# A change to a kernel

A Trainium2 kernel in raw Bass. Each change is traced through the code before it is run; then its result is given, and at the end why.

## The inputs

The reference program's inputs, by name, type and shape:

~~~text
L0_attn_x: float32 [16, 512, 256]
L0_attn_Wq: float32 [256, 256]
L0_attn_bq: float32 [256]
L0_attn_Wk: float32 [256, 256]
L0_attn_bk: float32 [256]
L0_attn_Wv: float32 [256, 256]
L0_attn_bv: float32 [256]
L0_attn_Wf: float32 [256, 256]
L0_attn_bf: float32 [256]
L0_ffn_router_w: float32 [256, 16]
L0_ffn_wg_r: float32 [16, 256, 64]
L0_ffn_wu_r: float32 [16, 256, 64]
L0_ffn_wd_r: float32 [16, 64, 256]
L0_ffn_wg_s: float32 [2, 256, 128]
L0_ffn_wu_s: float32 [2, 256, 128]
L0_ffn_wd_s: float32 [2, 128, 256]
~~~

## The kernel

This version passes the check below. Parts that the changes do not touch are left out, as marked.

~~~python
from contextlib import ExitStack
import concourse.bass as bass
from concourse import mybir
F32 = mybir.dt.float32
F32R = mybir.dt.float32r
BF16 = mybir.dt.bfloat16
F16 = mybir.dt.float16
I32 = mybir.dt.int32
ALU = mybir.AluOpType
ACT = mybir.ActivationFunctionType
X = mybir.AxisListType.X
P = 128
B, S, D = 16, 512, 256
H, HD = 16, 16
NT = S // P
ND = D // P
E = 16
ME, MS = 64, 128
NSH = 2
GH = 4
NG = H // GH
UNITS = 10
SETS = ((0, 4), (4, 8), (8, 10))
HB = P // HD
PARTS = 3
ROWS_S = 6 * HD + 3
ROWS_P = ROWS_S + 2
QB = (0, 0, 0, 1, 1, 2)
KB = (0, 1, 2, 0, 1, 0)
EPS = 1e-5
BIG = 1e30
VR = 32
VW = HD + 1
GROUPS = (((0, 6), (6, 16)), ((0, 12), (12, 16)))
RT = 256
N_BIAS = 6
N_ONES = 3
def group_of(l, b):
    for g, (b0, b1) in enumerate(GROUPS[l]):
        if b0 <= b < b1:
            return g
def group_size(l, g):
    return GROUPS[l][g][1] - GROUPS[l][g][0]
CAP = max(group_size(l, g) for l in range(2) for g in range(len(GROUPS[l]))) * S + RT
SPARE = E * CAP
ALL_GROUPS = tuple((l, g) for l in range(2) for g in range(len(GROUPS[l])))
def n_tiles(l, g):
    return group_size(l, g) * S * 2 // RT + E - 1
class Book:
    def __init__(self):
        self.events = {}
        self.final = False
class Signal:
    def __init__(self, ctx, nc, book, name, unit=1):
        self.sem = ctx.enter_context(nc.semaphore(name))
        self.name, self.unit, self.book = name, unit, book
        if not book.final:
            book.events[name] = {}
        self.events = book.events[name]
        self.value = 0
    def step(self, *key):
        self.value += self.unit
        if not self.book.final:
            assert key not in self.events, (self.name, key)
            self.events[key] = self.value
        assert self.events[key] == self.value, (self.name, key)
        return self.sem, self.unit
    def at(self, *key):
        return self.sem, self.events[key] if self.book.final else 1
NAMES = ("PE", "ACT", "DVE", "POOL", "SP")
NORMS = ("moments", "centre", "norm", "transpose")
LAYERED = ("logits", "route", "rank", "position", "gate", "up", "split", "down", "put", "gather", "combine")
BANKS = {"row": 3, "score": 2, "out": 1, "fill": 3, "wide": 6}
EARLY = range(2, min(6, GROUPS[0][0][1]))
def many_tiles(l, g):
    return (l, g) in (ALL_GROUPS[0], ALL_GROUPS[-1])
def first_buffer(b):
    return b if b in EARLY else b % 2
def norm_buffer(kind, l, b):
    return 1 if kind == "att" else first_buffer(b) if l == 0 else 0
def act_buffer(kind, l, b):
    return 0 if kind == "att" else 1 if l else b % 3 if b < GROUPS[0][0][1] else b % 2
LAST_BORROWED = max(b for b in range(GROUPS[0][0][1]) if b % 3 == 2)
def y_buffer(l, b):
    return b % 5 if l == 1 else 0
class Plan:
    def __init__(self):
        self.queues = {n: {} for n in NAMES}
        self.size = {}
        self.order = {n: [] for n in NAMES}
        self.before, self.bank, self.index = {}, {}, {}
        self.known = set()
    def part(self, at, engine, cost, piece, needs=(), takes=(), lag=0.2):
        name, *of = piece
        line = (name, *of[:2]) if name in NORMS else (name, of[0]) if name in LAYERED else name
        self.queues[engine].setdefault(line, []).append(
            (at, len(self.known), (piece, engine), cost, lag, needs, takes))
        self.known.add((piece, engine))
    def homes(self, kind):
        if kind.startswith("bank/"):
            return list(range(8))
        return list(range(self.size.get(kind, 1)))
    def run(self):
# ... lines 104 to 112 left out
        now, events, self.end = 0.0, [], 0.0
        def finished(freed):
            return all(key in done and done[key][0] <= now for key in freed)
        def place(kind, got):
# ... lines 117 to 185 left out
    def limit(self, use):
        return BANKS[use]
    def started(self, key, now, cost):
        pass
def set_of(u):
    return next(c for c, (u0, u1) in enumerate(SETS) if u0 <= u < u1)
def schedule():
    plan = Plan()
    plan.size.update(x_ffn=2, x_early=len(EARLY), x_att=3, y_tail=4, wide_x=4, wide_w=6, v=2, p0=1, p1=1, p2=1, pair=2, o_raw=1, t_x=3, t_w=3, t_xt=2, t_h=2,
                     t_y=3)
    def part(at, engine, cost, piece, *needs, **more):
        plan.part(at, engine, cost, piece, needs, **more)
    def bank(use, key, *freed):
        return "bank/" + use, key, freed
    def moments_and_norm(at, kind, l, b, ready):
        moments, centre, norm = ((name, kind, l, b) for name in ("moments", "centre", "norm"))
        buffer = norm_buffer(kind, l, b)
        freed = [(("transpose", kind, l, b, d), "PE") for d in range(ND)]
        if kind == "ffn":
            freed.append((("position", l, b), "POOL landed"))
        part(at, "DVE", 2.15, moments, ready, takes=[("mom_" + kind, ("mom", kind, l, b), [(norm, "ACT")])])
        part(at + 0.01, "POOL", 1.05, moments, (moments, "DVE"))
        part(at + 0.02, "DVE", 0.2, centre, (moments, "POOL"))
        part(at + 0.02, "ACT", 2.07, norm, (centre, "DVE"),
             takes=[(f"xn{buffer}", ("xn", kind, l, b), freed)])
    def fill(kind, l, b):
        return "wide" if kind == "ffn" and (l == 0 and b < GROUPS[0][0][1] or l == 1 and b == B - 1) else "fill"
    def transposes(at, kind, l, b, ready):
        used = [(("up", l, b, NSH - 1), "PE")] if kind == "ffn" else \
            [(("qk", b, 1, w), "PE") for w in range(2)] + [(("v", b, 1), "PE")]
        for d in range(ND):
            piece = "transpose", kind, l, b, d
            takes = [bank(fill(kind, l, b), ("xt", kind, l, b, d), (piece, "DVE"))]
            if d == 0:
                takes.append((f"act{act_buffer(kind, l, b)}", ("act", kind, l, b), used))
            part(at, "PE", 0.6, piece, ready, takes=takes, lag=0.3)
            part(at, "ACT", 0.6, piece, (piece, "PE"))
            part(at, "DVE", 0.69, piece, (piece, "ACT"))
    def split(kind, l, b):
        return [(("transpose", kind, l, b, d), "DVE") for d in range(ND)]
    def routing(at, l, b):
        logits, route, rank, position = ((name, l, b) for name in ("logits", "route", "rank", "position"))
# ... lines 228 to 235 left out
        part(at[2], "ACT", 0.45, rank, (route, "DVE"))
        part(at[2], "DVE", 1.05, rank, (rank, "ACT"))
        part(at[3], "DVE", 1.15, position, (rank, "PE"))
        part(at[3], "POOL", 9.8, position, (position, "DVE"), lag=2.5)
    def shared(at, l, b):
        for j in range(NSH):
            gate, up, halves = (("gate", l, b, j), ("up", l, b, j), ("split", l, b, j))
            t = at[j]
            part(t, "PE", 1.5, gate, *split("ffn", l, b), takes=[
                bank(fill("ffn", l, b), gate, (gate, "DVE"))], lag=0.3)
            part(t, "ACT", 0.6, gate, (gate, "PE"), takes=[("th", ("th", l, b, j), [(gate, "DVE")])])
            part(t, "DVE", 0.69, gate, (gate, "ACT"),
                 takes=[("h", ("h", l, b, j), [(halves, "ACT"), (halves, "POOL")])])
            part(t + 0.01, "PE", 1.5, up, (gate, "PE"), takes=[bank(fill("ffn", l, b), up, (up, "DVE"))], lag=0.3)
            part(t + 0.01, "DVE", 0.69, up, (up, "PE"), (gate, "DVE"))
            part(at[2 + j], "ACT", 0.63, halves, (up, "DVE"), takes=[
                (f"hs{j}", ("hs", l, b, j), [(("down", l, b, 1), "PE")])])
            part(at[2 + j], "POOL", 1.28, halves, (halves, "ACT"))
        for half in range(2):
            down = "down", l, b, half
            part(at[4 + half], "PE", 1.65, down, *[(("split", l, b, j), "POOL") for j in range(NSH)],
                 takes=[bank(fill("ffn", l, b), ("y", l, b, half), (down, "DVE"))], lag=0.3)
            part(at[4 + half], "DVE", 0.69, down, (down, "PE"))
        part(at[6], "SP", 0.4, ("put", l, b), *[(("down", l, b, half), "DVE") for half in range(2)], lag=3.7)
    def tile(at, l, g, j, pace=1.0):
        x, weights, flip, hidden, made, put = (
            (name, l, g, j) for name in ("tile x", "tile weights", "tile transpose", "tile hidden", "tile out",
                                         "tile put"))
        sent = [(("position", l, b), "POOL") for b in range(*GROUPS[l][g])]
        fills = [(("fill", l, g), "SP")] + ([(("fill", l, g), "ACT")] if many_tiles(l, g) else [])
        last = [(("values", B - 1, NG - 1, 2), "PE")] if (l, g) == ALL_GROUPS[-1] else \
            [(("attention weights",), "DVE")] if (l, g) == ALL_GROUPS[0] else []
        part(at - 2.5, "SP", 0.8, x, *fills, *sent, *last,
             takes=[("wide_x" if many_tiles(l, g) else "t_x", ("t_x", l, g, j), [(flip, "PE")])], lag=4.5)
        part(at - (4.0 if many_tiles(l, g) else 2.5), "SP", 0.9, weights, (("table", l, g), "DVE"),
             (("expert weights",), "SP"), *last,
             takes=[("wide_w" if many_tiles(l, g) else "t_w", ("t_w", l, g, j), [(made, "PE")])], lag=4.5)
        fill = "wide" if many_tiles(l, g) else "fill"
        part(at, "PE", 0.65, flip, (x, "SP"), takes=[
            bank(fill, ("tx", l, g, j), (flip, "ACT")), ("t_xt", ("t_xt", l, g, j), [(hidden, "PE")])], lag=0.3)
        part(at, "ACT", 0.58, flip, (flip, "PE"))
        part(at + 0.6 * pace, "PE", 1.1, hidden, (flip, "ACT"), (weights, "SP"), takes=[
            bank(fill, ("tgu", l, g, j), (hidden, "DVE")), ("t_h", ("t_h", l, g, j), [(made, "PE")])], lag=0.3)
        part(at + 0.6 * pace, "ACT", 0.38, hidden, (hidden, "PE"),
             takes=[("t_th", ("t_th", l, g, j), [(hidden, "DVE")])])
        part(at + 0.6 * pace, "DVE", 0.98, hidden, (hidden, "ACT"))
        part(at + 1.0 * pace, "PE", 0.65, made, (hidden, "DVE"), takes=[
            bank(fill, ("ty", l, g, j, t), (made, "ACT")) for t in range(2)], lag=0.3)
        if many_tiles(l, g):
            part(at + 1.0 * pace, "ACT", 1.5, made, (made, "PE"),
                 takes=[("t_y", ("t_y", l, g, j), [(made, "ACT landed")])], lag=3.5)
        else:
            part(at + 1.0 * pace, "ACT", 0.8, made, (made, "PE"),
                 takes=[("t_y", ("t_y", l, g, j), [(put, "SP landed")])])
            part(at + 2.0 * pace, "SP", 0.57, put, (made, "ACT"), lag=3.0)
    def gathering(at, l, b):
        g = group_of(l, b)
        made = [(("tile out", l, g, j), "ACT landed") if many_tiles(l, g) else (("tile put", l, g, j), "SP landed")
                for j in range(n_tiles(l, g))]
        gather, combine = ("gather", l, b), ("combine", l, b)
        part(at - 1.0, "DVE", 1.15, gather, (("table", l, g), "DVE"), (("position", l, b), "POOL landed"))
        tail = y_buffer(l, b) > 0
        needs = [(("score", B - 1, NG - 1, UNITS - 1), "PE")] if tail else []
        if (l, b) == (0, 0):
            needs = [(("up", 0, LAST_BORROWED, NSH - 1), "PE")]
        part(at, "POOL", 9.8, gather, (gather, "DVE"), *made, *needs, takes=[
            ("y_tail" if tail else "y_tok", ("y_tok", l, b), [(combine, "DVE")])], lag=2.5)
        if l == 0:
            part(at, "SP", 0.45, gather, (("put", 0, b), "SP"),
                 takes=[("x_att", ("x_att", b), [(("put", 1, b), "SP landed")])], lag=3.7)
        else:
            part(at, "SP", 0.45, gather, (("put", 1, b), "SP"),
                 takes=[("x_ffn", ("x_ffn", 1, b), [(("out", b), "SP landed")])], lag=3.7)
        part(at + 0.5, "DVE", 3.5, combine, (gather, "POOL"), (gather, "SP"))
    part(-1.0, "SP", 8.0, ("expert weights",), lag=12.0)
    part(20.2, "ACT", 4.3, ("attention weights",))
    part(20.2, "DVE", 4.3, ("attention weights",), (("attention weights",), "ACT"))
    part(20.3, "PE", 1.0, ("bias",), (("attention weights",), "DVE"), takes=[
        bank("fill", ("bias",), (("bias",), "DVE"))], lag=0.3)
    part(20.3, "DVE", 0.45, ("bias",), (("bias",), "PE"))
    part(8 * GROUPS[0][0][1], "SP", 2.0, ("stack rows",), *[(("put", 0, b), "SP landed") for b in EARLY],
         *[(("position", 0, b), "POOL landed") for b in EARLY], lag=4.0)
    def feed_forward(g, begin, step, tiles_from, pace):
        b0, b1 = GROUPS[0][g]
        scale = min(1.0, step / 8)
        for b in range(b0, b1):
            t = begin + step * (b - b0)
            part(t - 6.3 if b > 1 else b - 9, "SP", 0.4, ("load", b),
                 takes=[("x_early" if b in EARLY else "x_ffn", ("x_ffn", 0, b), [(("put", 0, b), "SP landed")])],
                 lag=3.8)
            moments_and_norm(t, "ffn", 0, b, (("load", b), "SP"))
            transposes(t + 2.0 * scale, "ffn", 0, b, (("norm", "ffn", 0, b), "ACT"))
            routing([t + scale * x for x in (3.0, 4.0, 5.5, 7.0)], 0, b)
            shared([t + scale * x for x in (4.5, 6.0, 5.6, 7.1, 8.0, 8.8, 9.5)], 0, b)
        sort(tiles_from - 3.2, 0, g)
        for j in range(n_tiles(0, g)):
            tile(tiles_from + pace * j, 0, g, j)
    def sort(at, l, g):
        part(at, "DVE", 2.7, ("table", l, g), *[(("position", l, b), "DVE") for b in range(*GROUPS[l][g])])
        n = ALL_GROUPS.index((l, g))
        old = [(("fill", *ALL_GROUPS[n - 1]), "SP")] if n else []
        if many_tiles(l, g):
            part(at + 0.1, "SP", 10.4, ("fill", l, g), (("table", l, g), "DVE"), *old, lag=4.0)
            part(at + 0.1, "ACT", 10.4, ("fill", l, g), (("table", l, g), "DVE"), *old, lag=4.0)
        else:
            part(at + 0.1, "SP", 20.8, ("fill", l, g), (("table", l, g), "DVE"), *old, lag=4.0)
# ... lines 342 to 398 left out
        for m, at in ((0, 9.3), (1, 16.3)):
# ... lines 400 to 427 left out
    for g in range(len(GROUPS[1])):
        t = start + 16 * GROUPS[1][g][1] + 13.4
        sort(t, 1, g)
        pace = max(1.0, (start + 16 * B - t) / n_tiles(1, g))
        for j in range(n_tiles(1, g)):
            tile(t + 3.9 + pace * j, 1, g, j)
        for b in range(*GROUPS[1][g]):
            at = t + 3.9 + pace * n_tiles(1, g) + 2 + 0.6 * (b - GROUPS[1][g][0])
            if not many_tiles(1, g):
                at = max(at, start + 16 * (B + 1) + 12.6 + 0.1 * b)
            gathering(at, 1, b)
            part(at + 1.1, "SP", 0.4, ("out", b), (("combine", 1, b), "DVE"), lag=3.7)
    plan.run()
    return plan
def build(nc, book, plan, a, out):
    ctx = ExitStack()
    with ctx:
        def sb(name, shape, dt=F32):
            return ctx.enter_context(nc.sbuf_tensor(name, shape, dt))
        def signal(name, unit=1):
            return Signal(ctx, nc, book, name, unit)
        before, order, index = plan.before, plan.order, plan.index
        bank = [ctx.enter_context(nc.psum_tensor(f"bank{i}", [P, 512], F32)) for i in range(8)]
        def psum(*key):
            return bank[plan.bank[key]]
        x_store = nc.dram_tensor("x_store", (B, S, D), F32).ap()
        sorted_x = {(l, g): nc.dram_tensor(f"sorted_x{l}{g}", (SPARE + RT, D), F32).ap()
                    for l, g in ALL_GROUPS}
        sorted_y = {(l, g): nc.dram_tensor(f"sorted_y{l}{g}", (n_tiles(l, g) * RT, D), F32).ap()
                    for l, g in ALL_GROUPS}
        expert_w = nc.dram_tensor("expert_w", (E, P, ND * P + D), F32).ap()
        o_store = nc.dram_tensor("o_store", (B, NG, P, S), F32).ap()
# ... lines 460 to 467 left out
        xn = [sb(f"xn{i}", [P, NT, D]) for i in range(2)]
        y_tok = sb("y_tok", [P, 2, NT, D])
# ... lines 470 to 506 left out
        placed = sb("placed", [P, 2, NT, E])
        top = sb("top", [P, 8, NT])
        e_top = sb("e_top", [P, 2, NT])
        base = {(l, g, i): sb(f"base{l}{g}{i}", [P, E]) for l, g in ALL_GROUPS for i in range(2)}
        position = sb("position", [P, B, 2, NT], I32)
        share = sb("share", [P, B, 2, NT])
        count = sb("count", [P, 4, E])
# ... lines 514 to 548 left out
        norm_step, act_lo, route_step, place_step, table_step = (signal(n) for n in (
            "norm_step", "act_lo", "route_step", "place_step", "table_step"))
        find_step, h_step, x_new, combined, qk_step, bias_step = (signal(n) for n in (
            "find_step", "h_step", "x_new", "combined", "qk_step", "bias_step"))
# ... lines 553 to 557 left out
        x_put = {(l, i): signal(f"x_put{l}{i}", 16) for l, n in ((0, 6), (1, 3)) for i in range(n)}
        x_got = {(l, i): signal(f"x_got{l}{i}", 16) for l in range(2) for i in range(3 if l == 0 else 2)}
        out_put = [signal(f"out_put{i}", 16) for i in range(2)]
        sent = [signal(f"sent{i}", 16) for i in range(6)]
        filled, filled_act = signal("filled", 16), signal("filled_act", 16)
        gathered = [signal(f"gathered{i}", 16) for i in range(5)]
        tx_in = [signal(f"tx_in{i}", 16) for i in range(7)]
        tw_in = [signal(f"tw_in{i}", 16) for i in range(9)]
        ty_put_sp, ty_put_act = ([signal(f"ty_put_{n}{i}", 16) for i in range(3)] for n in ("sp", "act"))
# ... lines 567 to 570 left out
        def sem(name):
            return ctx.enter_context(nc.semaphore(name))
# ... lines 573 to 583 left out
        def att_dst(c, w, k):
            ap = w_attn[:, c, w, k, :]
            return ap.rearrange("p (m d h) -> p m h d", m=ND, h=HB) if w < 2 else \
                ap.rearrange("p (m h d) -> p m h d", m=ND, h=HB)
        def att_src(w, k):
            return raw_attn[:, w, k, :].rearrange("p (m h d) -> p m h d", m=ND, h=HB)
        tail_y = [y_tok[:, :, :, :]] + [
            t.bitcast(F32)[:, 2048 * i:2048 * (i + 1)].rearrange("p (k t d) -> p k t d", k=2, t=NT)
            for t in (q_flat, k_flat) for i in range(2)]
        for flat, of in ((q_flat, x_ffn), (k_flat, xn)):
            of += [flat.bitcast(F32)[:, NT * D * i:NT * D * (i + 1)].rearrange("p (t d) -> p t d", d=D)
                   for i in range(4)]
        def x_of(kind, l, b):
            return x_att[b % 3] if kind == "att" or l == 1 else x_ffn[first_buffer(b)]
        def x_home(l, g, j):
            return index["t_x", l, g, j] + (3 if many_tiles(l, g) else 0)
        def w_home(l, g, j):
            return index["t_w", l, g, j] + (3 if many_tiles(l, g) else 0)
        def ty_put(l, g, j):
            return (ty_put_act if many_tiles(l, g) else ty_put_sp)[index["t_y", l, g, j]]
        def put_rows(l, g, j):
            return sorted_y[l, g][RT * j:RT * j + RT].rearrange("(i p) d -> p i d", p=P)
        def sent_all(l, g):
            return {norm_buffer("ffn", l, b): b for b in range(*GROUPS[l][g])}.items()
        def forward(h):
            return h < H // 2
        def keys(h, qt):
            return (0, P * (qt + 1)) if forward(h) else (P * qt, S)
        def tile_of(g, hh, r):
            kt = r if forward(GH * g) else NT - 1 - r
            q0, q1 = (P * kt, S) if forward(GH * g) else (0, P * (kt + 1))
            unit = (hh, GH + hh, 2 * GH + hh // 2, GH + hh)[r]
            col = (0, 0, 256 * (hh % 2), 384)[r]
            return kt, unit, col, q0, q1
        def unit_tiles(g, u):
            return [(hh, r) for hh in range(GH) for r in range(NT) if tile_of(g, hh, r)[1] == u]
        def row_col(g, hh, r):
            return tile_of(g, hh, r)[2] if forward(GH * g) or r % 2 == 0 else 0 if r == 3 else P
        def row_tile(g, hh, r):
            return NT - 1 - r if forward(GH * g) else r
        def p_of(u):
            c = set_of(u)
            return p_buf[c][:, u - SETS[c][0], :]
        block = ctx.enter_context(nc.Block())
        @block.sync
        def _(sp):
# ... lines 630 to 633 left out
            def rows(t, row):
                return t[bass.ds(row, RT), :].rearrange("(i p) d -> p i d", p=P)
            def early_or_late(l, g):
                if (l, g) == ALL_GROUPS[0]:
                    sp.wait_ge(*w_lo.at("attn", 3 * ND - 1))
                elif (l, g) == ALL_GROUPS[-1]:
                    sp.wait_ge(*o_full.at(B - 1, NG - 1, 2))
            def do(name, *of):
# ... lines 642 to 660 left out
                elif name == "stack rows":
                    for b in EARLY:
                        sp.wait_ge(*x_put[0, b].at(b))
                        sp.wait_ge(*sent[b].at(0, b, 2 * NT - 1))
                        for d in range(ND):
                            sp.wait_ge(*xt_full.at("ffn", 0, b, d))
                    sp.dma_start(q_stack[6 * HD:ROWS_S, :, :], a["q_rows"]).then_inc(aug_in, 16)
# ... lines 668 to 675 left out
                elif name == "tile x":
                    l, g, j = of
                    i = x_home(l, g, j)
                    if j == 0:
                        sp.wait_ge(*table_step.at(l, g, "row"))
                        sp.wait_ge(*filled.at(l, g, E - 2 if many_tiles(l, g) else E - 1))
                        if many_tiles(l, g):
                            sp.wait_ge(*filled_act.at(l, g, E - 1))
                        early_or_late(l, g)
                        if (l, g) == (0, 0):
                            sp.wait_ge(spare_in, 16 * len(ALL_GROUPS))
                        for i_sent, b in sent_all(l, g):
                            sp.wait_ge(*sent[i_sent].at(l, b, 2 * NT - 1))
                    if before["t_x", l, g, j]:
                        sp.wait_ge(*tx_full.at(*before["t_x", l, g, j][1:]))
                    row = sp.value_load(tile_i[l, g][j:j + 1, 1:2])
                    sp.dma_start(t_x[i][:, :, :], rows(sorted_x[l, g], row)).then_inc(*tx_in[i].step(*of))
                elif name == "tile weights":
                    l, g, j = of
# ... lines 695 to 781 left out
        def _(pe):
            tenant = {}
            def take(key, freed, *freed_key):
                i = plan.bank[key]
                if i in tenant:
                    old, old_key = tenant[i]
                    pe.wait_ge(*old.at(*old_key))
                tenant[i] = freed, freed_key
                return bank[i]
            def product(dst, left, right, first, last):
                pe.matmul(dst, left(0), right(0), start=first, stop=False, skip_group_check=True)
                pe.matmul(dst, left(0), right(1), start=False, stop=False, skip_group_check=True)
                return pe.matmul(dst, left(1), right(0), start=False, stop=last, skip_group_check=True)
            def act_ready(*key):
                pe.wait_ge(*act_hi.at(*key, ND - 1))
                pe.wait_ge(*act_lo.at(*key, ND - 1))
            def token_product(ps, half, src, w):
                for i in range(2):
                    t = 2 * half + i
                    for d in range(ND):
                        ins = product(ps[:, D * i:D * i + D], lambda c: src[:, c, d, P * t:P * t + P],
                                      lambda c: w_attn[:, c, w, d, :], i == 0 and d == 0, d == ND - 1)
                return ins
# ... lines 805 to 1011 left out
        def _(act):
            def do(name, *of):
                if name == "transpose":
                    kind, l, b, d = of
                    act.wait_ge(*xt_full.at(*of))
                    if d == 0 and before["act", kind, l, b]:
                        _, old_kind, old_l, old = before["act", kind, l, b]
                        if old_kind == "ffn":
                            act.wait_ge(*up_full.at(old_l, old, NSH - 1))
                        else:
                            for w in range(2):
# ... lines 1023 to 1049 left out
                elif name == "norm":
# ... lines 1051 to 1053 left out
                    if before["xn", kind, l, b]:
                        _, old_kind, old_l, old = before["xn", kind, l, b]
                        for d in range(ND):
                            act.wait_ge(*xt_full.at(old_kind, old_l, old, d))
                        if old_kind == "ffn":
                            act.wait_ge(*sent[norm_buffer(old_kind, old_l, old)].at(old_l, old, 2 * NT - 1))
                    for t in range(NT):
                        act.activation(to[:, t, :], x[:, t, :], ACT.Identity, bias=offset[kind][:, t:t + 1],
                                       scale=rstd[kind][:, t:t + 1]).then_inc(*normal.step(kind, l, b, t))
# ... lines 1063 to 1157 left out
            act.wait_ge(set_done, 4)
            act.activation(w_route[:, :, 0:E], raw_route, ACT.Copy).then_inc(*w_hi.step("route"))
            for i, (what, w) in enumerate((("gate", w_gate), ("up", w_up), ("down", w_down))):
                act.activation(w[:, 0, :, :].rearrange("p k n -> p (k n)"), raw_shared[:, i, :], ACT.Copy
# ... lines 1162 to 1165 left out
        def _(dve):
# ... lines 1167 to 1198 left out
            def centre(kind, l, b):
                dve.wait_ge(*rstd_done.at(kind, l, b))
                dve.wait_ge(*norm_step.at(kind, l, b, "mean"))
                dve.scalar_tensor_tensor(offset[kind][:, :], mean[kind][:, :], -1.0, rstd[kind][:, :], ALU.mult,
                                         ALU.mult).then_inc(*norm_step.step(kind, l, b, "offset"))
            def rest_free(*who):
                if before["rest", *who]:
                    dve.wait_ge(*qk_third.at(*before["rest", *who][2:]))
            def wide(i):
                return top[:, i, :].unsqueeze(2).broadcast_to((P, NT, E))
            def choose(l, b):
                def done(name, ins):
                    ins.then_inc(*route_step.step(l, b, name))
                    dve.wait_ge(*route_step.at(l, b, name))
# ... lines 1213 to 1231 left out
                def done(name, ins):
                    ins.then_inc(*route_step.step(l, b, name))
                    dve.wait_ge(*route_step.at(l, b, name))
# ... lines 1235 to 1244 left out
            def place(l, b):
                newest["placed"] = l, b
                def done(name, ins):
                    ins.then_inc(*place_step.step(l, b, name))
                    dve.wait_ge(*place_step.at(l, b, name))
                g = group_of(l, b)
                n = b - GROUPS[l][g][0]
# ... lines 1252 to 1254 left out
                if n:
                    dve.wait_ge(*place_step.at(l, b - 1, "base"))
                done("rank", dve.tensor_tensor(ranked[:, :, :], ps[:, 0:NT * E].rearrange("p (t e) -> p t e", e=E),
                                               old.unsqueeze(1).broadcast_to((P, NT, E)), ALU.add))
                dve.tensor_tensor(base[l, g, (n + 1) % 2][:, :], ps[:, NT * E:NT * E + E], old, ALU.add
                                  ).then_inc(*place_step.step(l, b, "base"))
                for k in range(2):
                    done(("mine", k), dve.tensor_tensor(placed[:, k], chosen[:, k], ranked[:, :, :], ALU.mult))
                with nc.allow_low_precision(reason="a sum of one whole number and zeros"):
                    dve.tensor_reduce(position[:, b], placed[:, :, :, :], X, ALU.add
                                      ).then_inc(*place_step.step(l, b, "position"))
            def table(l, g):
                def done(name, ins):
                    ins.then_inc(*table_step.step(l, g, name))
                    dve.wait_ge(*table_step.at(l, g, name))
                n = group_size(l, g)
                now = base[l, g, n % 2][:, :]
                n_of, tiles, end, past = (count[:, i, :] for i in range(4))
                dve.wait_ge(*place_step.at(l, GROUPS[l][g][1] - 1, "base"))
                if (l, g) != (0, 0):
                    old = ALL_GROUPS[ALL_GROUPS.index((l, g)) - 1]
                    dve.wait_ge(*filled.at(*old, E - 2 if many_tiles(*old) else E - 1))
                    if many_tiles(*old):
                        dve.wait_ge(*filled_act.at(*old, E - 1))
# ... lines 1279 to 1293 left out
            def find(l, b):
                def done(name, ins):
                    ins.then_inc(*find_step.step(l, b, name))
                    dve.wait_ge(*find_step.at(l, b, name))
                g = group_of(l, b)
                at = position[:, b].rearrange("p k t -> p (k t)")
                dve.wait_ge(*place_step.at(*newest["placed"], "position"))
                dve.wait_ge(*sent[norm_buffer("ffn", l, b)].at(l, b, 2 * NT - 1))
                dve.wait_ge(*table_step.at(l, g, "row"))
                done("past", dve.scalar_tensor_tensor(
                    beyond[:, :, :], at.unsqueeze(2).broadcast_to((P, 2 * NT, E)), -float(CAP),
# ... lines 1305 to 1308 left out
                done("rows", dve.tensor_reduce(beyond_rows[:, :], beyond[:, :, :], X, ALU.add))
                dve.tensor_tensor(at, at, beyond_rows[:, :], ALU.subtract).then_inc(*find_step.step(l, b, "at"))
            def maximum(b, g, u):
                dve.wait_ge(*row_full.at(b, g, u))
# ... lines 1313 to 1328 left out
            def do(name, *of):
# ... lines 1330 to 1354 left out
                    dve.scalar_tensor_tensor(h_buf[:, :], th_buf[:, :], 1.0, psum("gate", *of)[:, :], ALU.add,
                                             ALU.mult).then_inc(*h_step.step(*of, "g"))
# ... lines 1357 to 1359 left out
                    dve.tensor_tensor(h_buf[:, :], psum("up", *of)[:, :], h_buf[:, :], ALU.mult
                                      ).then_inc(*h_step.step(*of, "u"))
# ... lines 1362 to 1384 left out
                elif name == "combine":
                    l, b = of
                    x = x_att[b % 3] if l == 0 else x_ffn[b % 2]
                    y = tail_y[y_buffer(l, b)]
                    dve.wait_ge(*x_got[l, b % (3 - l)].at(b))
                    dve.wait_ge(*gathered[y_buffer(l, b)].at(l, b, 2 * NT - 1))
                    dve.wait_ge(*route_step.at(l, b, "share"))
                    for k in range(2):
                        for t in range(NT):
# ... lines 1394 to 1456 left out
            dve.wait_ge(const_in, 32)
            dve.wait_ge(*w_hi.at("route"))
            dve.tensor_tensor(w_route[:, :, E:2 * E], raw_route, w_route[:, :, 0:E].bitcast(F32),
                              ALU.subtract).then_inc(*w_lo.step("route"))
            for i, (what, w) in enumerate((("gate", w_gate), ("up", w_up), ("down", w_down))):
                dve.wait_ge(*w_hi.at(what))
# ... lines 1463 to 1468 left out
        def _(pool):
            def do(name, *of):
                if name == "moments":
                    kind, l, b = of
                    pool.wait_ge(*norm_step.at(*of, "eps"))
                    pool.tensor_tensor(rstd[kind][:, :], var_eps[kind][:, :], minus_half[:, :], ALU.pow
                                       ).then_inc(*rstd_done.step(*of))
                elif name == "position":
                    l, b = of
                    buffer = norm_buffer("ffn", l, b)
                    pool.wait_ge(*place_step.at(l, b, "position"))
                    for k in range(2):
                        for t in range(NT):
                            pool.indirect_dma_start(
                                sorted_x[l, group_of(l, b)],
                                bass.IndirectOffsetOnAxis(ap=position[:, b, k, t:t + 1], axis=0),
                                xn[buffer][:, t, :], None).then_inc(*sent[buffer].step(l, b, NT * k + t))
                elif name == "gather":
                    l, b = of
                    g = group_of(l, b)
                    pool.wait_ge(*find_step.at(l, b, "at"))
                    if b == GROUPS[l][g][0]:
                        n = n_tiles(l, g)
                        for j in range(n - 3, n):
                            pool.wait_ge(*ty_put(l, g, j).at(l, g, j))
                    if before["y_tok", l, b]:
                        pool.wait_ge(*combined.at(*before["y_tok", l, b][1:], 2 * NT - 1))
                    elif y_buffer(l, b) == 0:
                        pool.wait_ge(*up_full.at(0, LAST_BORROWED, NSH - 1))
                    else:
                        pool.wait_ge(*score_full.at(B - 1, NG - 1, UNITS - 1))
                    y = tail_y[y_buffer(l, b)]
                    for k in range(2):
                        for t in range(NT):
                            pool.indirect_dma_start(
                                y[:, k, t, :], None, sorted_y[l, g],
                                bass.IndirectOffsetOnAxis(ap=position[:, b, k, t:t + 1], axis=0)
                            ).then_inc(*gathered[y_buffer(l, b)].step(l, b, NT * k + t))
                elif name == "split":
                    l, b, j = of
                    pool.wait_ge(*h_hi.at(*of))
                    pool.tensor_tensor(hs_buf[j][1][:, :], h_buf[:, :], hs_buf[j][0][:, :].bitcast(F32),
                                       ALU.subtract).then_inc(*h_lo.step(*of))
                elif name == "bias":
                    b, = of
                    if b == 0:
                        pool.wait_ge(*bias_step.at("sum"))
                    pool.wait_ge(*normal.at("att", 0, b, NT - 1))
                    x = x_att[b % 3]
                    pool.tensor_tensor(x[:, :, :], x[:, :, :],
                                       bias_f[:, :].unsqueeze(1).broadcast_to((P, NT, D)), ALU.add
                                       ).then_inc(*bias_added.step(b))
                elif name == "qk rest":
                    b, m, w = of
                    pool.wait_ge(*qk_second.at(*of))
                    pool.tensor_tensor(qk_part[w][:, 2, :], rest[w][:, :], qk_part[w][:, 1, :], ALU.subtract
                                       ).then_inc(*qk_third.step(*of))
                elif name == "mask":
                    b, g, c = of
                    ahead = forward(GH * g)
                    for u in range(*SETS[c]):
                        pool.wait_ge(*exp_done.at(b, g, u))
                    width = (S, S, S // 2)[c]
                    whole = p_buf[c][:, :, :].rearrange("p u (k x) -> p (u k) x", x=width)
# ... lines 1533 to 1537 left out
                elif name == "heads":
                    b, m = of
                    pool.wait_ge(*o_got[m].at(b, 1))
                    pool.wait_ge(*den_done.at(b, m, NT - 1))
                    pool.tensor_tensor(o_pack[:, m, :], o_pack[:, m, :], den[:, :], ALU.mult
                                       ).then_inc(*o_ready.step(b, m))
            zero = pool.to_reg(0.0)
            pool.memset(minus_half[:, :], -0.5).then_inc(ones_done, 1)
            for v in v_rows:
                pool.memset(v[:, :], 1.0).then_inc(ones_done, 1)
            pool.wait_ge(ones_done, N_ONES)
            pool.wait_ge(bias_in, 16 * N_BIAS)
            for piece in order["POOL"]:
                do(*piece)
_INS = ["L0_attn_x", "L0_attn_Wq", "L0_attn_bq", "L0_attn_Wk", "L0_attn_bk", "L0_attn_Wv", "L0_attn_bv",
        "L0_attn_Wf", "L0_attn_bf", "L0_ffn_router_w", "L0_ffn_wg_r", "L0_ffn_wu_r", "L0_ffn_wd_r",
        "L0_ffn_wg_s", "L0_ffn_wu_s", "L0_ffn_wd_s"]
def constants():
# ... lines 1556 to 1558 left out
    rev = np.tile(np.arange(E, 0, -1, dtype=np.float32), NT)
# ... lines 1560 to 1565 left out
    up, low = np.triu(np.full((P, P), neg), 1), np.tril(np.full((P, P), neg), -1)
    cbf = np.concatenate([eye, up, up, low, low, np.triu(ones, 1), ones], 1).astype(bf16)
    half = H // 2
    base = np.float32(24.0 ** (1.0 / half))
# ... lines 1570 to 1580 left out
def kernel(**inputs):
# ... lines 1582 to 1588 left out
    for final in (False, True):
        book.final = final
        nc = _bacc.Bacc("TRN2", target_bir_lowering=False, num_devices=1)
        aps = {n: nc.dram_tensor(f"in_{n}", v.shape, _mybir.dt.from_np(v.dtype), kind="ExternalInput").ap()
               for n, v in arrays.items()}
        out = nc.dram_tensor("out_0_dram", (B, S, D), F32, kind="ExternalOutput").ap()
# ... lines 1595 to 1598 left out
~~~

## The check

Each version is built for the chip and then run in the instruction-level simulator with its race detector on. The run must end, and the outputs must be finite and agree with the reference within bounds. A version can fail by a data race, a semaphore race, a deadlock, NaN or inf, wrong values, a read of memory that it has not written, or a refusal by the build. The simulator fills memory that was never written with NaN and refuses most reads of bytes that still belong to an earlier tile. The race detector takes semaphore waits and drains, with what follows from them, as order. Queue order serves between TensorE's matmuls and transposes, except in the row-tile case below; on another engine it does not order a compute instruction's write after an earlier compute instruction's read, whatever the distance. It also counts as data races, when nothing orders them, two engines on one PSUM bank and 32-partition quadrant, reads included; two matmuls from different row tiles of one tiling mode into one bank and quadrant; and two Pool instructions in which different Q7 cores both read or both write the same 16 partitions, the cores being counted from each operand's start partition. A wait on an engine's compute instruction covers its earlier compute instructions. Most reads of SBUF or PSUM bytes last written under another tensor's name are refused, padding included.

## Change 1, to the kernel above

~~~diff
--- before.py
+++ after.py
@@ -69,7 +69,7 @@
         return self.sem, self.events[key] if self.book.final else 1
 NAMES = ("PE", "ACT", "DVE", "POOL", "SP")
 NORMS = ("moments", "centre", "norm", "transpose")
-LAYERED = ("logits", "route", "rank", "position", "gate", "up", "split", "down", "put", "gather", "combine")
+LAYERED = ("logits", "route", "rank", "position", "scatter", "fetch", "gate", "up", "split", "down", "put", "gather", "combine")
 BANKS = {"row": 3, "score": 2, "out": 1, "fill": 3, "wide": 6}
 EARLY = range(2, min(6, GROUPS[0][0][1]))
 def many_tiles(l, g):
@@ -81,8 +81,13 @@
 def act_buffer(kind, l, b):
     return 0 if kind == "att" else 1 if l else b % 3 if b < GROUPS[0][0][1] else b % 2
 LAST_BORROWED = max(b for b in range(GROUPS[0][0][1]) if b % 3 == 2)
+Y_EARLY = 0
 def y_buffer(l, b):
-    return b % 5 if l == 1 else 0
+    return (b - Y_EARLY) % 5 if l == 1 and b >= Y_EARLY else 0
+def apart_out(l, b):
+    return 3 if l == 0 and b < GROUPS[0][0][1] else 1
+def apart_back(l, b):
+    return 3 if l == 1 and b >= Y_EARLY else 1
 class Plan:
     def __init__(self):
         self.queues = {n: {} for n in NAMES}
@@ -202,7 +207,7 @@
         buffer = norm_buffer(kind, l, b)
         freed = [(("transpose", kind, l, b, d), "PE") for d in range(ND)]
         if kind == "ffn":
-            freed.append((("position", l, b), "POOL landed"))
+            freed.append((("scatter", l, b, 2 * NT - 1), "POOL landed"))
         part(at, "DVE", 2.15, moments, ready, takes=[("mom_" + kind, ("mom", kind, l, b), [(norm, "ACT")])])
         part(at + 0.01, "POOL", 1.05, moments, (moments, "DVE"))
         part(at + 0.02, "DVE", 0.2, centre, (moments, "POOL"))
@@ -236,7 +241,10 @@
         part(at[2], "ACT", 0.45, rank, (route, "DVE"))
         part(at[2], "DVE", 1.05, rank, (rank, "ACT"))
         part(at[3], "DVE", 1.15, position, (rank, "PE"))
-        part(at[3], "POOL", 9.8, position, (position, "DVE"), lag=2.5)
+        for n in range(2 * NT):
+            d = apart_out(l, b)
+            some = [(("scatter", l, b, n - d), "POOL landed")] if n >= d else []
+            part(at[3] + 0.01 * n, "POOL", 1.25, ("scatter", l, b, n), (position, "DVE"), *some, lag=2.2)
     def shared(at, l, b):
         for j in range(NSH):
             gate, up, halves = (("gate", l, b, j), ("up", l, b, j), ("split", l, b, j))
@@ -261,7 +269,7 @@
         x, weights, flip, hidden, made, put = (
             (name, l, g, j) for name in ("tile x", "tile weights", "tile transpose", "tile hidden", "tile out",
                                          "tile put"))
-        sent = [(("position", l, b), "POOL") for b in range(*GROUPS[l][g])]
+        sent = [(("scatter", l, b, 2 * NT - 1), "POOL") for b in range(*GROUPS[l][g])]
         fills = [(("fill", l, g), "SP")] + ([(("fill", l, g), "ACT")] if many_tiles(l, g) else [])
         last = [(("values", B - 1, NG - 1, 2), "PE")] if (l, g) == ALL_GROUPS[-1] else \
             [(("attention weights",), "DVE")] if (l, g) == ALL_GROUPS[0] else []
@@ -293,20 +301,24 @@
         made = [(("tile out", l, g, j), "ACT landed") if many_tiles(l, g) else (("tile put", l, g, j), "SP landed")
                 for j in range(n_tiles(l, g))]
         gather, combine = ("gather", l, b), ("combine", l, b)
-        part(at - 1.0, "DVE", 1.15, gather, (("table", l, g), "DVE"), (("position", l, b), "POOL landed"))
+        part(at - 1.0, "DVE", 1.15, gather, (("table", l, g), "DVE"), (("scatter", l, b, 2 * NT - 1), "POOL landed"))
         tail = y_buffer(l, b) > 0
         needs = [(("score", B - 1, NG - 1, UNITS - 1), "PE")] if tail else []
         if (l, b) == (0, 0):
             needs = [(("up", 0, LAST_BORROWED, NSH - 1), "PE")]
-        part(at, "POOL", 9.8, gather, (gather, "DVE"), *made, *needs, takes=[
-            ("y_tail" if tail else "y_tok", ("y_tok", l, b), [(combine, "DVE")])], lag=2.5)
+        for n in range(2 * NT):
+            d = apart_back(l, b)
+            some = [(("fetch", l, b, n - d), "POOL landed")] if n >= d else []
+            takes = [("y_tail" if tail else "y_tok", ("y_tok", l, b), [(combine, "DVE")])] if n == 0 else []
+            part(at + 0.01 * n, "POOL", 1.25, ("fetch", l, b, n), (gather, "DVE"), *made, *needs, *some,
+                 takes=takes, lag=2.2)
         if l == 0:
             part(at, "SP", 0.45, gather, (("put", 0, b), "SP"),
                  takes=[("x_att", ("x_att", b), [(("put", 1, b), "SP landed")])], lag=3.7)
         else:
             part(at, "SP", 0.45, gather, (("put", 1, b), "SP"),
                  takes=[("x_ffn", ("x_ffn", 1, b), [(("out", b), "SP landed")])], lag=3.7)
-        part(at + 0.5, "DVE", 3.5, combine, (gather, "POOL"), (gather, "SP"))
+        part(at + 0.5, "DVE", 3.5, combine, (("fetch", l, b, 2 * NT - 1), "POOL"), (gather, "SP"))
     part(-1.0, "SP", 8.0, ("expert weights",), lag=12.0)
     part(20.2, "ACT", 4.3, ("attention weights",))
     part(20.2, "DVE", 4.3, ("attention weights",), (("attention weights",), "ACT"))
@@ -314,7 +326,7 @@
         bank("fill", ("bias",), (("bias",), "DVE"))], lag=0.3)
     part(20.3, "DVE", 0.45, ("bias",), (("bias",), "PE"))
     part(8 * GROUPS[0][0][1], "SP", 2.0, ("stack rows",), *[(("put", 0, b), "SP landed") for b in EARLY],
-         *[(("position", 0, b), "POOL landed") for b in EARLY], lag=4.0)
+         *[(("scatter", 0, b, 2 * NT - 1), "POOL landed") for b in EARLY], lag=4.0)
     def feed_forward(g, begin, step, tiles_from, pace):
         b0, b1 = GROUPS[0][g]
         scale = min(1.0, step / 8)
@@ -433,7 +445,7 @@
             tile(t + 3.9 + pace * j, 1, g, j)
         for b in range(*GROUPS[1][g]):
             at = t + 3.9 + pace * n_tiles(1, g) + 2 + 0.6 * (b - GROUPS[1][g][0])
-            if not many_tiles(1, g):
+            if not many_tiles(1, g) and b >= Y_EARLY:
                 at = max(at, start + 16 * (B + 1) + 12.6 + 0.1 * b)
             gathering(at, 1, b)
             part(at + 1.1, "SP", 0.4, ("out", b), (("combine", 1, b), "DVE"), lag=3.7)
@@ -1473,37 +1485,42 @@
                     pool.wait_ge(*norm_step.at(*of, "eps"))
                     pool.tensor_tensor(rstd[kind][:, :], var_eps[kind][:, :], minus_half[:, :], ALU.pow
                                        ).then_inc(*rstd_done.step(*of))
-                elif name == "position":
-                    l, b = of
+                elif name == "scatter":
+                    l, b, n = of
+                    k, t = divmod(n, NT)
                     buffer = norm_buffer("ffn", l, b)
-                    pool.wait_ge(*place_step.at(l, b, "position"))
-                    for k in range(2):
-                        for t in range(NT):
-                            pool.indirect_dma_start(
-                                sorted_x[l, group_of(l, b)],
-                                bass.IndirectOffsetOnAxis(ap=position[:, b, k, t:t + 1], axis=0),
-                                xn[buffer][:, t, :], None).then_inc(*sent[buffer].step(l, b, NT * k + t))
-                elif name == "gather":
-                    l, b = of
+                    if n == 0:
+                        pool.wait_ge(*place_step.at(l, b, "position"))
+                    if n >= apart_out(l, b):
+                        pool.wait_ge(*sent[buffer].at(l, b, n - apart_out(l, b)))
+                    pool.indirect_dma_start(
+                        sorted_x[l, group_of(l, b)],
+                        bass.IndirectOffsetOnAxis(ap=position[:, b, k, t:t + 1], axis=0),
+                        xn[buffer][:, t, :], None).then_inc(*sent[buffer].step(*of))
+                elif name == "fetch":
+                    l, b, n = of
+                    k, t = divmod(n, NT)
                     g = group_of(l, b)
-                    pool.wait_ge(*find_step.at(l, b, "at"))
-                    if b == GROUPS[l][g][0]:
-                        n = n_tiles(l, g)
-                        for j in range(n - 3, n):
+                    if n == 0:
+                        pool.wait_ge(*find_step.at(l, b, "at"))
+                    if n == 0 and b == GROUPS[l][g][0]:
+                        for j in range(n_tiles(l, g) - 3, n_tiles(l, g)):
                             pool.wait_ge(*ty_put(l, g, j).at(l, g, j))
-                    if before["y_tok", l, b]:
+                    y, landed = tail_y[y_buffer(l, b)], gathered[y_buffer(l, b)]
+                    if n >= apart_back(l, b):
+                        pool.wait_ge(*landed.at(l, b, n - apart_back(l, b)))
+                    if n > 0:
+                        pass
+                    elif before["y_tok", l, b]:
                         pool.wait_ge(*combined.at(*before["y_tok", l, b][1:], 2 * NT - 1))
                     elif y_buffer(l, b) == 0:
                         pool.wait_ge(*up_full.at(0, LAST_BORROWED, NSH - 1))
                     else:
                         pool.wait_ge(*score_full.at(B - 1, NG - 1, UNITS - 1))
-                    y = tail_y[y_buffer(l, b)]
-                    for k in range(2):
-                        for t in range(NT):
-                            pool.indirect_dma_start(
-                                y[:, k, t, :], None, sorted_y[l, g],
-                                bass.IndirectOffsetOnAxis(ap=position[:, b, k, t:t + 1], axis=0)
-                            ).then_inc(*gathered[y_buffer(l, b)].step(l, b, NT * k + t))
+                    pool.indirect_dma_start(
+                        y[:, k, t, :], None, sorted_y[l, g],
+                        bass.IndirectOffsetOnAxis(ap=position[:, b, k, t:t + 1], axis=0)
+                    ).then_inc(*landed.step(*of))
                 elif name == "split":
                     l, b, j = of
                     pool.wait_ge(*h_hi.at(*of))
~~~

### Trace

1. Hunks in order.
 - `LAYERED` gains "scatter" and "fetch" as planner lines keyed by layer.
 - `Y_EARLY = 0`, a rewritten `y_buffer`, and new `apart_out` and `apart_back` giving distance 3 or 1.
 - Plan: the freed key of `xn` buffers becomes the landing of scatter 7.
 - Plan: one POOL part "position" becomes eight "scatter" parts, each needing the landing of part `n - d`.
 - Plan: `tile` needs scatter 7 of each batch.
 - Plan: "gather" on POOL becomes eight "fetch" parts; `y_tok`/`y_tail` is taken at n == 0; `combine` needs fetch 7.
 - Plan: `stack rows` needs scatter 7 landed; one `if` gains `b >= Y_EARLY`.
 - Pool code: one indirect DMA per piece, with new waits on `sent[buffer]` and `gathered[...]`.

2. `y_buffer`: with `Y_EARLY = 0`, `(b - 0) % 5 if l == 1 and b >= 0 else 0` equals the old `b % 5 if l == 1 else 0`. Buffers 0 to 4 match the five `gathered` semaphores and five `tail_y` views. The added `and b >= Y_EARLY` is always true. Both close with no change in value.

3. Planner names. `line = ... (name, of[0]) if name in LAYERED` gives ("scatter", l) and ("fetch", l), so pieces queue by `at`. The offsets 0.01*n span 0.07. Layer-1 gathers are spaced by at least 0.1 or 0.6 in the printed lines, so the eight fetches of a batch are not interleaved by `at` with the next batch's. The printed needs on ("position", .., "POOL landed") and (gather, "POOL") are all renamed. Body of `run` and the parts in lines 342 to 427 are left out; whether an old key survives there cannot be read, and no guess is made.

4. Are the values of `step` and `at` still consistent? The old key was `step(l, b, NT * k + t)`. The new is `step(*of)` with of = (l, b, n), and `divmod(n, NT)` yields k = n // 4, t = n % 4: n = 0 gives (0,0), n = 3 gives (0,3), n = 7 gives (1,3). The same eight keys arise, so readers at `2 * NT - 1` find theirs. On a buffer's first batch the values run 16, 32, ..., 128.

5. Do removed waits come back? "position" waited on `place_step.at(l, b, "position")`; that stays at n == 0 and later pieces follow it on the Pool queue. For fetch, `find_step`, the three `ty_put` waits, and the `combined`/`up_full`/`score_full` choice all stay at n == 0. Pool's in-order sequencer cannot issue n = 1 before n = 0 has passed its waits, so reads of `position`, writes into `y` and reads of `sorted_y` remain ordered. Operands of the DMAs are the same slices as before. This closes.

6. Can a Pool wait for a piece that comes later on its own queue? Piece n waits for `n - d`, with d at least 1, in the same line, and the planner needs that landing. So no self-wait arises: scatter 3 waits for scatter 0, already issued.

7. Distance 1: for l = 0, b = 6, buffer 0, values go on from 128. Scatter 0 brings 144; scatter 1 first executes `wait_ge(sent[0], 144)`. Only scatter 0 of that batch is outstanding, provided batch 0's eight have landed. That follows because the norm into a reused `xn` waits `sent[...].at(old_l, old, 2 * NT - 1)`. Thus 144 means exactly that scatter 0 has landed. Clean. Layer-0 fetches, also distance 1, close in the same way, the prior batch being held by `combined`.

8. Distance 3: for l = 0, b = 0, `apart_out` returns 3 as 0 < 6, and `norm_buffer("ffn", 0, 0)` is 0. Scatters 0, 1 and 2 issue with no wait between them, all doing `then_inc(*sent[0].step(...))` to reach 16, 32, 48. Then scatter 3 executes `pool.wait_ge(*sent[buffer].at(l, b, n - apart_out(l, b)))`, that is sent[0] >= 16. Which increments can meet it? Three DMAs, 48 increments in all, are in flight on one semaphore.

9. Does the queue order them? The Trainium skill, in its DMA page, states that two DMAs through one engine are not ordered in their completion, and that with two DMAs in flight sharing one semaphore a wait for the earlier one's count can pass on the later one's engine increments; it asks for one semaphore per in-flight slot. SWDGE posts +1 from each of 16 engines, so 16 may be made of 8 from scatter 0, 5 from scatter 1 and 3 from scatter 2. The wait does not identify scatter 0. No other wait between pieces 0 and 3 is printed: the `place_step` wait is at n == 0 only.

10. A middle and a last trip: scatter 5 waits for 48 (piece 2) with 3 and 4 issued, and possibly earlier ones too; scatter 7 waits for 80 (piece 4) with 5 and 6 outstanding. All have the same ambiguity. The wait only paces, and no data depends on it, since every reader of the rows waits for the total 128, which needs all eight. So no wrong value or data race follows. The semaphore race remains, because the check counts a wait that different increments can meet regardless of what it protects.

11. Was that form already in the earlier version? There `sent` and `gathered` were waited on only at `2 * NT - 1`, the full total of what had been issued, which just one set of increments can reach. The new intermediate waits are a different kind. Layer-1 fetches repeat it: `apart_back(1, b)` is 3 for all b, and `gathered[b % 5]` is waited on at its first value while three fetches are in flight.

12. Weighing: buffers, keys, operand slices and retained waits close. The pacing wait at scatter (0, 0, 3) is met early, on every schedule, before any layer-1 fetch. It can be satisfied by increments of scatters 0, 1 and 2 in any mixture. The forecast is a semaphore race on `sent0`; the left-out planner lines are the remaining uncertainty.

Verdict before the run: it fails with a semaphore race (chance of passing: 14 in 100).

### Result

The version failed with a semaphore race.

~~~text
SemaphoreRace: Pool (I-31540) waits for semaphore $176 sent0 >= 16, which can be met by Pool (I-31531) (incremented it to 16) and also by Pool (I-31537) (incremented it to 48): on hardware the wait may pass after either.
~~~

## Trying a fix

Steps 8 and 9 found this: `sent0 >= 16` is scatter 3's wait, and I-31531 (16) or I-31537 (48) can meet it. Each intermediate wait must count everything issued, so windows of `d` wait at `n - 1`. Step 11's `gathered` waits and both planner needs change likewise.

~~~diff
--- before.py
+++ after.py
@@ -244,5 +244,5 @@
         for n in range(2 * NT):
             d = apart_out(l, b)
-            some = [(("scatter", l, b, n - d), "POOL landed")] if n >= d else []
+            some = [(("scatter", l, b, n - 1), "POOL landed")] if n and n % d == 0 else []
             part(at[3] + 0.01 * n, "POOL", 1.25, ("scatter", l, b, n), (position, "DVE"), *some, lag=2.2)
     def shared(at, l, b):
@@ -309,5 +309,5 @@
         for n in range(2 * NT):
             d = apart_back(l, b)
-            some = [(("fetch", l, b, n - d), "POOL landed")] if n >= d else []
+            some = [(("fetch", l, b, n - 1), "POOL landed")] if n and n % d == 0 else []
             takes = [("y_tail" if tail else "y_tok", ("y_tok", l, b), [(combine, "DVE")])] if n == 0 else []
             part(at + 0.01 * n, "POOL", 1.25, ("fetch", l, b, n), (gather, "DVE"), *made, *needs, *some,
@@ -1492,6 +1492,6 @@
                     if n == 0:
                         pool.wait_ge(*place_step.at(l, b, "position"))
-                    if n >= apart_out(l, b):
-                        pool.wait_ge(*sent[buffer].at(l, b, n - apart_out(l, b)))
+                    if n and n % apart_out(l, b) == 0:
+                        pool.wait_ge(*sent[buffer].at(l, b, n - 1))
                     pool.indirect_dma_start(
                         sorted_x[l, group_of(l, b)],
@@ -1508,6 +1508,6 @@
                             pool.wait_ge(*ty_put(l, g, j).at(l, g, j))
                     y, landed = tail_y[y_buffer(l, b)], gathered[y_buffer(l, b)]
-                    if n >= apart_back(l, b):
-                        pool.wait_ge(*landed.at(l, b, n - apart_back(l, b)))
+                    if n and n % apart_back(l, b) == 0:
+                        pool.wait_ge(*landed.at(l, b, n - 1))
                     if n > 0:
                         pass
~~~

With distance 3, pieces 3 and 6 wait for 48 and 96 above the batch's start, exactly all that has been issued, and later increments follow those waits on the Pool queue. Distance 1 is unchanged. No semaphore or buffer is added. The planner's new landing times may reorder other pieces or change the `y_tail` slots against `b % 5`, and the first race may have hidden a fault there; this seems the smaller chance. Chance of passing: 83 in 100.

The patched version passed the check.

The pass confirms the patch as a whole; no hunk was tested alone, `gathered` never showed its race, and the patched version was not run on a chip. The fault is cured with more order than needed: at distance 3, piece 3 also waits for pieces 1 and 2, which gives up the sliding overlap for windows of 3, 3 and 2. "Each intermediate wait must count everything issued" is too strong: one semaphore per in-flight slot would also do.

## Why change 1 failed

The rule is that no increment outside those a wait counts may be able to fill its count: it has to come after the wait, or after the counted increments. The Trainium skill's DMA page gives the hardware side: two DMAs in flight on one semaphore can fill an earlier one's count.

In the earlier kernel the printed waits on `sent` name only `2 * NT - 1`, the batch's last count. The norm that reuses the buffer waits for that count, so later scatters on the same semaphore come after the counted increments.

On a chip the wait really could pass early, but it only paces: the printed readers of the scattered rows wait for the full total, and the earlier kernel issued all eight unpaced. The code therefore points to the checker alone; not run.

The trace in hindsight. Steps 8 and 9 decided it. A false phrase is in step 11: "`gathered[b % 5]` is waited on at its first value". `gathered[0]` also counts the layer-0 fetches, so its first layer-1 wait in the failing version is for 2064 if all 16 layer-0 batches of 128 come first, an order that rests on left-out planner lines; 16 is right only for b = 1 to 4. The step's "the full total of what had been issued" is also too strong: `find` may wait for a batch's last count on `sent` after the next batch of that buffer has been issued, which is safe because that batch comes after the counted increments. The step's race on `gathered` stands on the code, not on a run; the patched version removes it by waiting for `n - 1` at n = 3 and 6. The other recounted values (48 for scatter 5, 80 for scatter 7, 128 in all, 144 after batch 6's first) hold for the failing version. Step 3 left the hidden planner lines open; the named instructions show that the build got through.

To carry over. When a change paces several in-flight DMAs by waiting for an intermediate count, check whether later DMAs that are ordered neither after the wait nor after the counted increments raise the same semaphore. If they do, the count does not identify the earlier DMA. Give each in-flight slot its own semaphore, let the wait count those DMAs too, or order them after the wait or after the counted increments.
